# A change to a kernel

A Trainium2 kernel in raw Bass. Each change is traced through the code before it is run; then its result is given, and at the end why.

## The inputs

From the reference program:

~~~python
kernel_name = 'mk_dlrm_tower_d1_rec_r8_82cdd1'
~~~

The reference program's inputs, by name, type and shape:

~~~text
r_dense_x: float32 [2048, 128]
ids: int32 [2048, 26]
tbl_0: float32 [1250, 128]
tbl_1: float32 [1250, 128]
tbl_2: float32 [1250, 128]
tbl_3: float32 [12500, 128]
tbl_4: float32 [1250, 128]
tbl_5: float32 [12500, 128]
tbl_6: float32 [1000, 128]
tbl_7: float32 [125000, 128]
tbl_8: float32 [12500, 128]
tbl_9: float32 [12500, 128]
tbl_10: float32 [12500, 128]
tbl_11: float32 [1000, 128]
tbl_12: float32 [1000, 128]
tbl_13: float32 [1250, 128]
tbl_14: float32 [1000, 128]
tbl_15: float32 [1000, 128]
tbl_16: float32 [12500, 128]
tbl_17: float32 [1000, 128]
tbl_18: float32 [12500, 128]
tbl_19: float32 [12500, 128]
tbl_20: float32 [1250, 128]
tbl_21: float32 [1000, 128]
tbl_22: float32 [1250, 128]
tbl_23: float32 [1250, 128]
tbl_24: float32 [1000, 128]
tbl_25: float32 [1000, 128]
W_top1: float32 [479, 512]
b_top1: float32 [512]
W_top2: float32 [512, 256]
b_top2: float32 [256]
W_top3: float32 [256, 1]
~~~

## The kernel

This version passes the check below. Parts that the changes do not touch are left out, as marked.

~~~python
from contextlib import ExitStack
import concourse.bass as bass
import numpy as np
from concourse import mybir
B, D, F = 2048, 128, 27
SIZES = [1250, 1250, 1250, 12500, 1250, 12500, 1000, 125000, 12500, 12500, 12500, 1000, 1000,
         1250, 1000, 1000, 12500, 1000, 12500, 12500, 1250, 1000, 1250, 1250, 1000, 1000]
P = 128
NB, TL, Q, G = 8, 2, 4, 32
C = B // NB
ROWS = 125
NT = 10
RESIDENT = sorted(range(26), key=lambda f: SIZES[f])[:NT]
CHUNKS = [SIZES[f] // ROWS for f in RESIDENT]
FIRST = [sum(CHUNKS[:j]) for j in range(NT + 1)]
KCH = FIRST[NT]
WIDE = 4
LEAD = 3
SLOTS = 3
GATHERED = [f for f in range(26) if f not in RESIDENT]
NG = len(GATHERED)
ORDER = RESIDENT + GATHERED + [26]
STAGES, UNIT = 5, 8 * D
# ... lines 24 to 29 stand in the diff
PAIRS = F * (F - 1) // 2
ZI, ZD = 9, 13
ZROWS = ZI * ZD
ZC = PAIRS // ZROWS
KROWS = [ZROWS] * (ZC - 1) + [ZROWS + 1, D]
# ... lines 35 to 38 left out
def w1_order():
    def row(a, b):
        a, b = min(a, b), max(a, b)
        return a * (F - 1) - a * (a - 1) // 2 + b - a - 1
    rows = [row(ORDER[r // F], ORDER[r % F]) for r in pair_rows()]
    return np.array(rows)
def build(nc, dense_t, row_ids, col_ids, tables, w1, w2, b2, w3, y):
# ... lines 46 to 51 stand in the diff
        def ps(name, shape, dt=fp32):
            return ctx.enter_context(nc.psum_tensor(name, shape, dt))
        def sem(name):
            return ctx.enter_context(nc.semaphore(name))
        ident = sb("ident", [P, P])
        ones = sb("ones", [P, 1])
        rowid = {n: sb(f"rowid{n}", [P, n]) for n in sorted(set(CHUNKS))}
        ids_all = sb("ids_all", [P, NB, TL, NG], i32)
        idb = sb("idb", [P, IDB, C], i32)
        ids_first = sb("ids_first", [NT, C], i32)
        ids_float = sb("ids_float", [NT, C])
# ... lines 63 to 68 stand in the diff
        et = sb("et", [P, TL, P // 2, F, 2])
        shared = nc.sbuf_base
        zc = sb("zc", [P, F, TL * G])
        z_hi, z_lo = (sb(n, [P, ZC, C], f32r) for n in ("z_hi", "z_lo"))
        h1_place = nc.sbuf_base
        h1_hi, h1_lo = (sb(n, [P, H1 // P, C], f32r) for n in ("h1_hi", "h1_lo"))
        z = nc.alloc_sbuf_tensor_at("z", [P, ZC, C], fp32, offset=h1_place)
        late_place = h1_place + H1 // P * C * 4
# ... lines 77 to 82 stand in the diff
        w2_hi, w2_lo = (sb(n, [P, H1 // P, H2], f32r) for n in ("w2_hi", "w2_lo"))
        w3s = sb("w3s", [P, H2 // P])
        b2s = sb("b2s", [P, H2 // P])
        ones_r = sb("ones_r", [P, 1], f32r)
        ys = sb("ys", [1, C])
        ring_t = [ps(f"ring_t{i}", [P, 512]) for i in range(2)]
# ... lines 89 to 102 stand in the diff
            return mlp[:, o * C:(o + 1) * C]
        def unit_slots(i):
            j, c, n = TABLE_UNITS[i]
            first = 8 * ((j + (1 if c else 0)) % SLOTS)
            return onehot[0:ROWS, first:first + n, :]
# ... lines 108 to 121 left out
        banks_cleared, ones_rounded = sem("banks_cleared"), sem("ones_rounded")
        numbers_ready, bias_row_ready = sem("numbers_ready"), sem("bias_row_ready")
        ids0_loaded, ids_loaded = sem("ids0_loaded"), sem("ids_loaded")
        ids_first_loaded, ids_float_ready, ids_spread = sem("ids_first_loaded"), sem("ids_float_ready"), sem("ids_spread")
# ... lines 126 to 129 left out
        hi_ready = sem("hi_ready")
        lo_ready = sem("lo_ready")
        onehot_ready = sem("onehot_ready")
        onehot_used = sem("onehot_used")
        picked_copied = sem("picked_copied")
        rows_transposed, transposed_copied = sem("rows_transposed"), sem("transposed_copied")
        products_ready, products_copied = sem("products_ready"), sem("products_copied")
        dense_hi_ready, dense_lo_ready = sem("dense_hi_ready"), sem("dense_lo_ready")
        z_hi_ready, z_lo_ready = ([sem(f"{n}{k}") for k in range(ZC)] for n in ("z_hi_ready", "z_lo_ready"))
        h1_hi_ready, h1_lo_ready = sem("h1_hi_ready"), sem("h1_lo_ready")
        scratch_written = sem("scratch_written")
        z_loaded = [sem(f"z_loaded{k}") for k in range(ZC)]
# ... lines 142 to 147 stand in the diff
        PAIR = NT // 2
        TU = (NG + 3) // 4
        TSIZE = [min(4, NG - 4 * u) for u in range(TU)]
        GS = 16
        GU = G // GS
# ... lines 153 to 160 stand in the diff
        def g_use(b, t, u):
            return b * (TL * GU) + t * GU + u
        def early(n, depth):
            return isinstance(n, int) and n < depth
        def turn(b, j):
            return (TURNS_FIRST if early(b, 1) else TURNS).get(j)
# ... lines 167 to 184 stand in the diff
            src = bass.AP(scratch.tensor, base + (28 * ZI * k + 1) * C, [[28 * C, n], [C, ZD], [1, C]])
            queue.dma_start(z[0:n * ZD, k, :], src).then_inc(z_loaded[k], 16)
            if k == ZC - 1:
                src = bass.AP(scratch.tensor, base + 14 * C, [[28 * C, ZD], [1, C]])
                queue.dma_start(z[ZROWS - ZD:ZROWS, k, :], src).then_inc(z_loaded[k], 16)
        block = ctx.enter_context(nc.Block())
        @block.sync
        def _(sp):
            def load_dense(b):
                sp.dma_start(dense_x[:, :], dense_t[:, bass.ds(b * C, C)]).then_inc(dense_loaded, 16)
            def load_idb(b, j):
                sp.dma_start(idb[:, j % IDB, :], col_ids[j, bass.ds(b * C, C)].partition_broadcast(P)).then_inc(idb_loaded[j % IDB], 16)
# ... lines 197 to 203 stand in the diff
                src = tables[RESIDENT[j]].rearrange("(p c) d -> p (c d)", c=CHUNKS[j])
                for rows_ in (slice(0, 112), slice(112, ROWS)):
                    sp.dma_start(stage[rows_, i % STAGES, 0:n * D],
                                 src[rows_, c * D:(c + n) * D]).then_inc(unit_loaded[i % STAGES], 16)
            def load_weights():
# ... lines 209 to 223 left out
                sp.dma_start(b2s[:, :], b2).then_inc(weights_loaded, 16)
            sp.dma_start(ids_all[:, 0, :, :], row_ids[:, 0]).then_inc(ids0_loaded, 16)
            sp.dma_start(ids_first[:, :], col_ids[:, 0:C]).then_inc(ids_first_loaded, 16)
            for i in range(STAGES):
                load_unit(i)
            load_dense(0)
            sp.dma_start(ids_all[:, 1:NB, :, :], row_ids[:, 1:NB]).then_inc(ids_loaded, 16)
            for i in range(STAGES, NU):
                load_unit(i)
# ... lines 233 to 254 stand in the diff
                    load_idb(b, j)
            def late_idb(b, tables_):
                for j in tables_:
                    sp.wait_ge(onehot_ready, b * NU + UNITS_UPTO[j - IDB])
                    load_idb(b, j)
            def next_dense(b):
                sp.wait_ge(dense_copied, b)
                sp.wait_ge(dense_hi_ready, b)
                sp.wait_ge(dense_lo_ready, b)
                load_dense(b)
            def block_transfers(b):
                early_idb(b + 1)
                if early(b, 1):
# ... lines 268 to 274 stand in the diff
                    store_y(b - 1)
# ... lines 276 to 284 stand in the diff
        @block.gpsimd
        def _(pool):
            def gather(b, t):
                for k, f in enumerate(GATHERED):
                    if k % 4 == 0 and b > 0:
                        pool.wait_ge(rows_transposed, (b - 1) * TL * TU + t * TU + k // 4 + 1)
# ... lines 291 to 307 left out
                    gather(b, t)
        @block.tensor
        def _(pe):
            def spread_ids(j):
                if j >= 2:
# ... lines 313 to 339 stand in the diff
                if not early(n, 2):
                    pe.wait_ge(transposed_copied, n - 1)
                for f in range(4 * u, 4 * u + TSIZE[u]):
                    last = nc.tensor.transpose(ring_t[(t * TU + u) % 2][:, (f % 4) * P:(f % 4 + 1) * P],
                                               rows[:, t, f, :], ident[:, :])
                last.then_inc(rows_transposed, 1)
            def products(b, t, u, half):
                if half == 0:
                    pe.wait_ge(transposed_copied, transposed(b, t))
                    if (t, u) == (0, 0):
                        pe.wait_ge(picked_copied, (b + 1) * PAIR)
                        pe.wait_ge(dense_copied, b + 1)
                    if t == 1:
                        pe.wait_ge(products_copied, g_use(b, 0, u) + 1)
                    elif not early(b, 1):
                        pe.wait_ge(products_copied, g_use(b - 1, 1, u) + 1)
                for k in range(half * GS // 2, (half + 1) * GS // 2):
                    for q in range(Q):
                        s = q * G + GS * u + k
                        one = et[:, t, s // 2, :, s % 2]
                        last = nc.tensor.matmul(gram[u][32 * q:32 * q + F, k * F:(k + 1) * F],
                                                one, one[:, 0:F], start=True, stop=True)
                if half == 1:
                    last.then_inc(products_ready, 1)
            def times(out, w_hi, w_lo, x_hi, x_lo, start, stop):
                nc.tensor.matmul(out, w_hi, x_lo, start=start, stop=False)
# ... lines 366 to 372 stand in the diff
                pe.wait_ge(dense_lo_ready, b + 1)
            def layer1(b, o, i):
                k = (i - 1) % (ZC + 1)
                n, cols = KROWS[k], slice(o * P, (o + 1) * P)
# ... lines 377 to 386 stand in the diff
                    last.then_inc(l1_full, 1)
            def layer2(b, o, i):
# ... lines 389 to 396 stand in the diff
                last = times(l2_out(b, o), w2_hi[:, i, cols], w2_lo[:, i, cols],
                             h1_hi[:, i, :], h1_lo[:, i, :], i == 0, i == H1 // P - 1)
                if i == H1 // P - 1:
                    last.then_inc(l2_full, 1)
            L1_TERMS, L2_TERMS = L1_UNITS * (ZC + 1), L2_UNITS * (H1 // P)
            def mlp_terms(b, first, n):
                for k in range(first, first + n):
                    if k < L1_TERMS:
                        layer1(b, k // (ZC + 1), k % (ZC + 1))
                    else:
                        layer2(b, (k - L1_TERMS) // (H1 // P), (k - L1_TERMS) % (H1 // P))
            def layer3(b):
                if last_block(b):
                    pe.wait_ge(y_ready, b)
                    for i in range(H2 // P):
                        pe.wait_ge(h2_ready, b * L2_UNITS + i + 1)
                        last = nc.tensor.matmul(l3_bank[:, 0:C], w3s[:, i:i + 1], h2[:, i, :],
# ... lines 414 to 428 stand in the diff
                if behind:
# ... lines 430 to 464 stand in the diff
            layer3(NB - 1)
        @block.scalar
        def _(act):
            def copy_picked(b, jj):
                act.wait_ge(onehot_used, b * NU + UNITS_UPTO[2 * jj + 1])
                src = ring_m[jj % 2][:, :].rearrange("d (h q t g e) -> d h q t g e", h=2, q=Q, t=TL, e=2)
                for t in range(TL):
                    out = et[:, t, :, 2 * jj:2 * jj + 2, :].rearrange("d (q g) f e -> d f q g e", q=Q)
                    last = nc.scalar.copy(out, src[:, :, :, t, :, :])
                last.then_inc(picked_copied, 1)
            def copy_transposed(b, t, u):
                act.wait_ge(rows_transposed, (b * TL + t) * TU + u + 1)
                nf = TSIZE[u]
                nc.scalar.copy(feature(t, NT + 4 * u, nf),
                               ring_t[(t * TU + u) % 2][:, 0:nf * P].rearrange("d (f s e) -> d f s e", f=nf, e=2)).then_inc(transposed_copied, 1)
            def table_hi(i):
                j, c, n = TABLE_UNITS[i]
# ... lines 482 to 487 stand in the diff
                if part < 2:
                    for c in (2 * part, 2 * part + 1):
                        n = KROWS[c]
                        last = nc.scalar.copy(w1_hi[0:n, c, :], stage[0:n, i % STAGES, (c % 2) * H1:(c % 2 + 1) * H1])
                else:
                    last = nc.scalar.copy(w2_hi[:, :, :].rearrange("p k n -> p (k n)"), stage[:, i % STAGES, :])
                last.then_inc(hi_ready, 1)
# ... lines 495 to 505 stand in the diff
                for k in range(ZC):
                    act.wait_ge(z_loaded[k], (b + 1) * ZDMAS[k] * 16)
                    nc.scalar.copy(z_hi[0:ZROWS, k, :], z[0:ZROWS, k, :]).then_inc(z_hi_ready[k], 1)
            def round_dense(b):
                act.wait_ge(dense_loaded, (b + 1) * 16)
                if not early(b, 1):
                    act.wait_ge(l1_full, b * L1_UNITS)
                nc.scalar.copy(dense_hi[:, :], dense_x[:, :]).then_inc(dense_hi_ready, 1)
            def relu1(b, o):
                act.wait_ge(l1_full, b * L1_UNITS + o + 1)
                if o == 0 and not early(b, 1):
                    act.wait_ge(l2_full, b * L2_UNITS)
# ... lines 518 to 525 stand in the diff
                    act.wait_ge(y_stored, b * 16)
                nc.scalar.copy(ys[0:1, :], l3_bank[:, 0:C]).then_inc(y_ready, 1)
            def copy_dense(b):
                act.wait_ge(dense_loaded, (b + 1) * 16)
                if not early(b, 1):
                    act.wait_ge(products_ready, b * TL * GU)
                nc.scalar.copy(et[:, :, :, F - 1, :].rearrange("d t (q g) e -> d q t g e", q=Q),
                               dense_x[:, :].rearrange("d (q t g e) -> d q t g e", q=Q, t=TL, e=2)).then_inc(dense_copied, 1)
            def step(b, j):
                if j == 2:
                    copy_dense(b)
                if turn(b, j):
                    copy_transposed(b, *turn(b, j))
                if j == Z_STEP and not early(b, 1):
                    round_z(b - 1)
                if j % 2 == 1:
# ... lines 542 to 590 stand in the diff
                table_hi(i)
                if i >= LEAD:
                    step(0, i - LEAD)
            round_dense(0)
# ... lines 595 to 612 stand in the diff
        def _(dve):
            def compare(b, i):
                j, c, n = TABLE_UNITS[i]
                if c == 0 and early(b, 1):
                    dve.wait_ge(ids_spread, j + 1)
                elif c == 0:
                    dve.wait_ge(idb_loaded[j % IDB], ((b - 1) * (NT // IDB) + j // IDB + 1) * 16)
                if not (early(b, 1) and i == [unit_slots_first(k) for k in range(NU)].index(unit_slots_first(i))):
                    dve.wait_ge(onehot_used, unit_used_before(b, i))
                first = sum(m for m in rowid if m < CHUNKS[j]) + c
# ... lines 623 to 625 left out
                nc.vector.tensor_tensor(unit_slots(i).rearrange("p n (s r) -> p n s r", r=WIDE), ids, row,
                                        ALU.is_equal).then_inc(onehot_ready, 1)
            def compare_table(b, j):
                for i in range(NU):
                    if TABLE_UNITS[i][0] == j:
                        compare(b, i)
            def dense_rest(b):
# ... lines 633 to 665 stand in the diff
                if part < 2:
                    for c in (2 * part, 2 * part + 1):
                        n = KROWS[c]
                        last = nc.vector.tensor_tensor(w1_lo[0:n, c, :], stage[0:n, i % STAGES, (c % 2) * H1:(c % 2 + 1) * H1],
                                                       w1_hi[0:n, c, :].bitcast(fp32), ALU.subtract)
                else:
                    w2_parts = (x[:, :, :].rearrange("p k n -> p (k n)") for x in (w2_lo, w2_hi))
                    last = nc.vector.tensor_tensor(next(w2_parts), stage[:, i % STAGES, :], next(w2_parts).bitcast(fp32), ALU.subtract)
# ... lines 674 to 686 left out
            for i in range(NU):
# ... lines 688 to 690 left out
                if 1 <= i < NT:
                    compare_table(0, i)
            dense_rest(0)
            for j in range(SLOTS):
# ... lines 695 to 723 stand in the diff
    import concourse.bacc as _bacc
    from concourse.bass_utils import run_bass_kernel_spmd as _run
    nc = _bacc.Bacc("TRN2", target_bir_lowering=False, num_devices=1)
    arrays, args = {}, {}
# ... lines 728 to 745 left out
~~~

## The check

Each version is built for the chip and then run in the instruction-level simulator with its race detector on. The run must end, and the outputs must be finite and agree with the reference within bounds. A version can fail by a data race, a semaphore race, a deadlock, NaN or inf, wrong values, a read of memory that it has not written, or a refusal by the build. The simulator fills memory that was never written with NaN and refuses most reads of bytes that still belong to an earlier tile.

## Change 1, to the kernel above

~~~diff
--- before.py
+++ after.py
@@ -24,6 +24,9 @@
 TABLE_UNITS = [(j, c, min(8, CHUNKS[j] - c)) for j in range(NT) for c in range(0, CHUNKS[j], 8)]
 UNITS_UPTO = [sum(1 for u in TABLE_UNITS if u[0] <= j) for j in range(NT)]
 NU = len(TABLE_UNITS)
+HALF_BANKS = [(i, h) for i, u in enumerate(TABLE_UNITS) for h in range((u[2] + 3) // 4)]
+LO_UPTO = [sum(1 for i, h in HALF_BANKS if i <= k) for k in range(NU)]
+NL = len(HALF_BANKS)
 W_UNITS = 3
 IDB = 5
 H1, H2 = 512, 256
@@ -46,6 +49,7 @@
     fp32, f32r, i32 = mybir.dt.float32, mybir.dt.float32r, mybir.dt.int32
     ALU, ACT = mybir.AluOpType, mybir.ActivationFunctionType
     scratch = nc.dram_tensor("scratch", (F * F, C), fp32, kind="Internal").ap()
+    scratch_last = nc.dram_tensor("scratch_last", (TL, Q, F * F, G), fp32, kind="Internal").ap()
     with ExitStack() as ctx:
         def sb(name, shape, dt=fp32):
             return ctx.enter_context(nc.sbuf_tensor(name, shape, dt))
@@ -63,6 +67,7 @@
         numbers_first = sb("numbers_first", [P, sum(sorted(set(CHUNKS))), WIDE])
         tab_hi = sb("tab_hi", [P, KCH, D], f32r)
         tab_lo = sb("tab_lo", [P, KCH, D], f32r)
+        onehot_place = nc.sbuf_base
         onehot = sb("onehot", [P, SLOTS * 8, C], f32r)
         rows = sb("rows", [P, TL, NG, D])
         dense_x = sb("dense_x", [P, C])
@@ -77,6 +82,10 @@
         h2 = nc.alloc_sbuf_tensor_at("h2", [P, H2 // P, C], fp32, offset=late_place)
         terms_hi, terms_lo = (nc.alloc_sbuf_tensor_at(n, [P, C], f32r, offset=late_place + (H2 // P + k) * C * 4)
                               for k, n in enumerate(("terms_hi", "terms_lo")))
+        z_last = nc.alloc_sbuf_tensor_at("z_last", [P, ZC, C], fp32, offset=onehot_place + 2 * 8 * C * 4)
+        h2_late = nc.alloc_sbuf_tensor_at("h2_late", [P, H2 // P, C], fp32, offset=onehot_place + 8 * C * 4)
+        late_hi, late_lo = (nc.alloc_sbuf_tensor_at(n, [P, C], f32r, offset=onehot_place + (8 + H2 // P + k) * C * 4)
+                            for k, n in enumerate(("late_hi", "late_lo")))
         stage = nc.alloc_sbuf_tensor_at("stage", [P, STAGES, UNIT], fp32, offset=shared)
         dense_hi, dense_lo = (sb(n, [P, C], f32r) for n in ("dense_hi", "dense_lo"))
         w1_hi, w1_lo = (sb(n, [P, ZC + 1, H1], f32r) for n in ("w1_hi", "w1_lo"))
@@ -89,14 +98,19 @@
         ring_m = [ps(f"ring_m{i}", [P, 512]) for i in range(2)]
         gram = [ps(f"gram{i}", [P, 512]) for i in range(2)]
         mlp = ps("mlp", [P, 512])
-        numbers = ps("numbers", [P, sum(rowid), WIDE])
+        spare = ps("spare", [P, 512])
+        numbers = spare[:, 0:sum(rowid) * WIDE].rearrange("p (n r) -> p n r", r=WIDE)
         l3_bank = mlp[0:1, :]
         def last_block(b):
             return isinstance(b, int) and b == NB - 1
         L1_UNITS, L2_UNITS = H1 // P, H2 // P
         def l1_out(b, o):
-            banks = [ring_m[1], ring_m[0], *(ring_t if last_block(b) else (ring_m[1], ring_m[0]))]
+            banks = [ring_m[1], ring_m[0], *ring_t] if last_block(b) else [ring_m[1], mlp, ring_m[1], ring_t[0]]
             return banks[o][:, 0:C]
+        def h2_of(b):
+            return h2_late if isinstance(b, int) and b == NB - 2 else h2
+        def terms_of(b):
+            return (late_hi, late_lo) if isinstance(b, int) and b == NB - 2 else (terms_hi, terms_lo)
         def l2_out(b, o):
             if last_block(b):
                 return gram[o][:, 0:C]
@@ -142,6 +156,9 @@
         l1_full = sem("l1_full")
         ones_set, h2_summed, terms_hi_ready = sem("ones_set"), sem("h2_summed"), sem("terms_hi_ready")
         h2_scaled, terms_ready = sem("h2_scaled"), sem("terms_ready")
+        hi_spread = sem("hi_spread")
+        last_written = [sem(f"last_written{t}_{n}") for t, n in ((0, "sp"), (1, "sp"), (1, "act"))]
+        last_loaded = [sem(f"last_loaded{k}") for k in range(ZC)]
         l2_full, h2_ready = sem("l2_full"), sem("h2_ready")
         l3_full, y_ready = sem("l3_full"), sem("y_ready")
         y_stored = sem("y_stored")
@@ -153,8 +170,10 @@
         ZDMAS = [1, 1, 2]
         STEPS = NT
         Z_STEP = 6
-        TURNS = {1: (0, 0), 3: (0, 1), 5: (0, 2), 7: (0, 3), 8: (1, 0), 9: (1, 1)}
-        TURNS_FIRST = {2: (0, 0), 4: (0, 1), 6: (0, 2), 7: (0, 3), 8: (1, 0), 9: (1, 1)}
+        AHEAD = 4
+        TURNS = {4: (0, 0), 5: (0, 1), 7: (0, 2), 9: (0, 3)}
+        TURNS_FIRST = {4: (0, 0), 5: (0, 1), 7: (0, 2), 8: (0, 3)}
+        NEXT_CHUNKS = [0, 2, 2, 2, 2, 2, 3, 3]
         gathered = [[sem(f"gathered{t}_{u}") for u in range(TU)] for t in range(TL)]
         def transposed(b, t):
             return (b * TL + t + 1) * TU
@@ -167,18 +186,36 @@
         def weight_unit(part):
             return NU + 1 + part
         def ids_over_partitions(b, j):
-            return gram[j % 2][:, 0:C] if early(b, 1) else idb[:, j % IDB, :]
+            if early(b, 1):
+                return spare[:, C:2 * C] if j % 2 else mlp[:, 0:C]
+            return idb[:, j % IDB, :]
+        def half_bank(i, h):
+            j, c, n = TABLE_UNITS[i]
+            first, m = FIRST[j] + c + 4 * h, min(4, n - 4 * h)
+            return slice(first, first + m), slice(4 * h * D, (4 * h + m) * D), gram[h][0:ROWS, 0:m * D]
         def products_in(t, u):
             return gram[u][:, 0:GS * F].rearrange("p (s j) -> p j s", j=F)
-        def products_out(t, u):
+        zc_last = zc[:, :, :].rearrange("p j s -> p (j s)").rearrange("p (t j s) -> p t j s", t=TL, j=F)
+        def products_out(b, t, u):
+            if last_block(b):
+                return zc_last[:, t, :, GS * u:GS * (u + 1)]
             return zc[:, :, t * G + GS * u:t * G + GS * (u + 1)]
-        def on_sp(b, t, q):
-            return not last_block(b) or t == 0 or q < Q // 2
-        def store_products(queue, b, t, q):
-            first, n = (t * G, G) if last_block(b) else (0, TL * G)
-            c = q * TL * G + first
-            queue.dma_start(scratch.rearrange("(i j) c -> i j c", j=F)[:, :, c:c + n],
-                            zc[32 * q:32 * q + F, :, first:first + n]).then_inc(scratch_written, 16)
+        def store_products(queue, q):
+            c = q * TL * G
+            queue.dma_start(scratch.rearrange("(i j) c -> i j c", j=F)[:, :, c:c + TL * G],
+                            zc[32 * q:32 * q + F, :, :]).then_inc(scratch_written, 16)
+        def store_last(queue, t, q, written):
+            queue.dma_start(scratch_last[t, q].rearrange("(i j) s -> i (j s)", j=F),
+                            zc_last[32 * q:32 * q + F, t].rearrange("p j s -> p (j s)")).then_inc(written, 16)
+        def load_last(queue, t, q, k):
+            base = scratch_last[t, q].offset
+            n = min(ZI, F - 1 - ZI * k)
+            c = q * TL * G + t * G
+            src = bass.AP(scratch_last.tensor, base + (28 * ZI * k + 1) * G, [[28 * G, n], [G, ZD], [1, G]])
+            queue.dma_start(z_last[0:n * ZD, k, c:c + G], src).then_inc(last_loaded[k], 16)
+            if k == ZC - 1:
+                src = bass.AP(scratch_last.tensor, base + 14 * G, [[28 * G, ZD], [1, G]])
+                queue.dma_start(z_last[ZROWS - ZD:ZROWS, k, c:c + G], src).then_inc(last_loaded[k], 16)
         def load_z(queue, k):
             base = scratch[0:1, :].offset
             n = min(ZI, F - 1 - ZI * k)
@@ -197,7 +234,7 @@
             def stage_free(i):
                 if i >= STAGES:
                     sp.wait_ge(hi_ready, min(NU, i - STAGES + 1))
-                    sp.wait_ge(lo_ready, min(NU, i - STAGES + 1))
+                    sp.wait_ge(lo_ready, LO_UPTO[min(NU - 1, i - STAGES)])
             def load_unit(i):
                 j, c, n = TABLE_UNITS[i]
                 stage_free(i)
@@ -233,22 +270,36 @@
             def store_y(b):
                 sp.wait_ge(y_ready, b + 1)
                 sp.dma_start(y[bass.ds(b * C, C), :].rearrange("s o -> o s"), ys[:, :]).then_inc(y_stored, 16)
-            def write_products(b, t):
-                sp.wait_ge(products_copied, g_use(b, t, GU - 1) + 1)
+            def write_products(b):
+                sp.wait_ge(products_copied, g_use(b, TL - 1, GU - 1) + 1)
                 for q in range(Q):
-                    if on_sp(b, t, q):
-                        store_products(sp, b, t, q)
+                    store_products(sp, q)
+            def last_exchange():
+                sp.wait_ge(products_copied, g_use(NB - 1, 0, GU - 1) + 1)
+                for q in range(Q):
+                    store_last(sp, 0, q, last_written[0])
+                sp.wait_ge(onehot_used, (NB - 1) * NU + UNITS_UPTO[NT - 2])
+                sp.wait_ge(last_written[0], Q * 16)
+                for k in range(ZC):
+                    for q in range(Q):
+                        load_last(sp, 0, q, k)
+                sp.wait_ge(products_copied, NB * TL * GU)
+                for q in range(Q // 2):
+                    store_last(sp, 1, q, last_written[1])
+                sp.wait_ge(last_written[1], Q // 2 * 16)
+                for k in range(ZC):
+                    for q in range(Q // 2):
+                        load_last(sp, 1, q, k)
             def read_z(b):
                 if early(b, 1):
                     sp.wait_ge(hi_ready, NU + W_UNITS)
-                    sp.wait_ge(lo_ready, NU + W_UNITS)
+                    sp.wait_ge(lo_ready, NL + W_UNITS)
                     sp.wait_ge(bias_row_ready, 2)
                 else:
                     sp.wait_ge(l2_full, b * L2_UNITS)
-                sp.wait_ge(scratch_written, (b + (TL if last_block(b) else 1)) * Q * 16)
+                sp.wait_ge(scratch_written, (b + 1) * Q * 16)
                 for k in range(ZC):
-                    if not (last_block(b) and k == ZC - 1):
-                        load_z(sp, k)
+                    load_z(sp, k)
             def early_idb(b):
                 for j in range(IDB):
                     sp.wait_ge(onehot_ready, (b - 1) * NU + UNITS_UPTO[NT - IDB + j])
@@ -268,7 +319,7 @@
                     load_weights()
                 late_idb(b + 1, range(IDB, IDB + SLOTS))
                 next_dense(b + 1)
-                write_products(b, TL - 1)
+                write_products(b)
                 late_idb(b + 1, range(IDB + SLOTS, NT))
                 read_z(b)
                 if not early(b, 1):
@@ -276,9 +327,7 @@
             block_transfers(0)
             with sp.Fori(1, NB - 1) as b:
                 block_transfers(b)
-            for t in range(TL):
-                write_products(NB - 1, t)
-            read_z(NB - 1)
+            last_exchange()
             store_y(NB - 2)
             store_y(NB - 1)
             sp.wait_ge(y_stored, NB * 16)
@@ -313,27 +362,32 @@
                     pe.wait_ge(onehot_ready, UNITS_UPTO[j - 2])
                 nc.tensor.matmul(ids_over_partitions(0, j), ident[0:NT, j:j + 1].broadcast_to([NT, P]), ids_float[:, :],
                                  start=True, stop=True).then_inc(ids_spread, 1)
-            def pick_rows(b, j):
-                if early(b, 1) and j + 2 < NT:
-                    spread_ids(j + 2)
-                if j == 0 and not early(b, 1):
-                    pe.wait_ge(picked_copied, b * PAIR)
-                if j % 2 == 0 and j >= 4:
-                    pe.wait_ge(picked_copied, b * PAIR + j // 2 - 1)
-                if early(b, 1):
-                    pe.wait_ge(hi_ready, UNITS_UPTO[j])
-                    pe.wait_ge(lo_ready, UNITS_UPTO[j])
+            def pick_chunks(b, j, first, n):
+                if first == 0:
+                    if early(b, 1) and j + 2 < NT:
+                        spread_ids(j + 2)
+                    if j == 0 and not early(b, 1):
+                        pe.wait_ge(picked_copied, b * PAIR)
+                    if j % 2 == 0 and j >= 4:
+                        pe.wait_ge(picked_copied, b * PAIR + j // 2 - 1)
+                    if early(b, 1):
+                        pe.wait_ge(hi_ready, UNITS_UPTO[j])
+                        pe.wait_ge(lo_ready, LO_UPTO[UNITS_UPTO[j] - 1])
                 out = ring_m[(j // 2) % 2][:, (j % 2) * C:(j % 2 + 1) * C]
-                for i, (unit, c, n) in enumerate(TABLE_UNITS):
+                for i, (unit, c, m) in enumerate(TABLE_UNITS):
                     if unit != j:
                         continue
-                    pe.wait_ge(onehot_ready, b * NU + i + 1)
                     chosen = unit_slots(i)
-                    for k in range(c, c + n):
+                    for k in range(max(c, first), min(c + m, first + n)):
+                        if k == c:
+                            pe.wait_ge(onehot_ready, b * NU + i + 1)
                         nc.tensor.matmul(out, tab_hi[0:ROWS, FIRST[j] + k, :], chosen[:, k - c, :], start=(k == 0), stop=False)
                         last = nc.tensor.matmul(out, tab_lo[0:ROWS, FIRST[j] + k, :], chosen[:, k - c, :],
                                                 start=False, stop=(k == CHUNKS[j] - 1))
-                    last.then_inc(onehot_used, 1)
+                        if k == c + m - 1:
+                            last.then_inc(onehot_used, 1)
+            def pick_rows(b, j):
+                pick_chunks(b, j, 0, CHUNKS[j])
             def transpose_rows(b, t, u):
                 pe.wait_ge(gathered[t][u], (b + 1) * TSIZE[u] * 16)
                 n = (b * TL + t) * TU + u
@@ -366,7 +420,7 @@
                 nc.tensor.matmul(out, w_lo, x_hi, start=False, stop=False)
                 return nc.tensor.matmul(out, w_hi, x_hi, start=False, stop=stop)
             def wait_for_layer1(b):
-                pe.wait_ge(lo_ready, NU + W_UNITS)
+                pe.wait_ge(lo_ready, NL + W_UNITS)
                 pe.wait_ge(bias_row_ready, 2)
                 wait_for_dense(b)
             def wait_for_dense(b):
@@ -377,10 +431,14 @@
                 if o == 0 and k < ZC:
                     pe.wait_ge(z_lo_ready[k], b + 1)
                 if i == 0 and not last_block(b):
-                    if o < 2:
-                        pe.wait_ge(picked_copied, (b + 1) * PAIR + PAIR - 1 + o)
-                    else:
-                        pe.wait_ge(h1_lo_ready, b * L1_UNITS + o - 1)
+                    if o == 0:
+                        pe.wait_ge(picked_copied, (b + 1) * PAIR + PAIR - 1)
+                    elif o == 1 and not early(b, 1):
+                        pe.wait_ge(y_ready, b)
+                    elif o == 2:
+                        pe.wait_ge(h1_lo_ready, b * L1_UNITS + 1)
+                    elif o == 3:
+                        pe.wait_ge(transposed_copied, transposed(b + 1, 1) - 1)
                 x_hi, x_lo = (z_hi[0:n, k, :], z_lo[0:n, k, :]) if k < ZC else (dense_hi[:, :], dense_lo[:, :])
                 last = times(l1_out(b, o), w1_hi[0:n, k, cols], w1_lo[0:n, k, cols], x_hi, x_lo, i == 0, i == ZC)
                 if i == ZC:
@@ -389,8 +447,8 @@
                 if (o, i) == (0, 0):
                     if last_block(b):
                         pe.wait_ge(products_copied, NB * TL * GU)
-                    elif not early(b, 1):
-                        pe.wait_ge(y_ready, b)
+                    else:
+                        pe.wait_ge(h1_lo_ready, b * L1_UNITS + 2)
                 if o == 0:
                     pe.wait_ge(h1_lo_ready, b * L1_UNITS + i + 1)
                 cols = slice(o * P, (o + 1) * P)
@@ -414,15 +472,16 @@
                                                 start=(i == 0), stop=(i == H2 // P - 1))
                 else:
                     pe.wait_ge(terms_ready, b + 1)
-                    nc.tensor.matmul(l3_bank[:, 0:C], ones_r[:, :], terms_lo[:, :], start=True, stop=False)
-                    last = nc.tensor.matmul(l3_bank[:, 0:C], ones_r[:, :], terms_hi[:, :], start=False, stop=True)
+                    hi, lo = terms_of(b)
+                    nc.tensor.matmul(l3_bank[:, 0:C], ones_r[:, :], lo[:, :], start=True, stop=False)
+                    last = nc.tensor.matmul(l3_bank[:, 0:C], ones_r[:, :], hi[:, :], start=False, stop=True)
                 last.then_inc(l3_full, 1)
             pe.wait_ge(banks_cleared, len(gram))
             pe.wait_ge(ones_rounded, 1)
             pe.wait_ge(consts_ready, 1 + len(rowid))
             def one_block(b):
                 behind = not early(b, 1)
-                for j in range(1, STEPS):
+                for j in range(AHEAD, STEPS):
                     if turn(b, j):
                         transpose_rows(b, *turn(b, j))
                     pick_rows(b, j)
@@ -430,35 +489,40 @@
                     wait_for_layer1(b - 1)
                 dealt = 0
                 for n in range(2 * TL * GU):
-                    if n == 2 or n == 3 and not last_block(b):
+                    if not last_block(b):
+                        for c in range(sum(NEXT_CHUNKS[:n]), sum(NEXT_CHUNKS[:n + 1])):
+                            pick_chunks(b + 1, c // 8, c % 8, 1)
+                        share = 3
+                    else:
+                        share = [3, 3, 3, 3, 4, 0, 0, 0][n]
+                    if behind:
+                        mlp_terms(b - 1, dealt, share)
+                        dealt += share
+                    products(b, n // (2 * GU), n // 2 % GU, n % 2)
+                    if n < TU:
                         transpose_rows(b, 1, n)
-                    if n == 4 and last_block(b):
-                        transpose_rows(b, 1, 3)
-                    if behind and not (last_block(b) and n > 4):
-                        mlp_terms(b - 1, dealt, 3)
-                        dealt += 3
-                    products(b, n // (2 * GU), n // 2 % GU, n % 2)
                 if last_block(b):
                     mlp_terms(b - 1, dealt, L1_TERMS + L2_TERMS - dealt)
-                    wait_for_dense(b)
-                    for o in range(L1_UNITS):
-                        layer1(b, o, 0)
                 else:
-                    pick_rows(b + 1, 0)
-                if behind:
-                    layer3(b - 1)
+                    for j in range(2, AHEAD):
+                        pick_rows(b + 1, j)
+                    if behind:
+                        layer3(b - 1)
             pe.wait_ge(ids_float_ready, 1)
             for j in range(2):
                 spread_ids(j)
-            pick_rows(0, 0)
+            for j in range(AHEAD):
+                pick_rows(0, j)
             one_block(0)
             pe.wait_ge(weights_loaded, 2 * 16)
             with pe.Fori(1, NB - 1) as b:
                 one_block(b)
             one_block(NB - 1)
-            for i in range(1, ZC + 1):
+            wait_for_dense(NB - 1)
+            for i in range(ZC + 1):
                 for o in range(H1 // P):
                     layer1(NB - 1, o, i)
+            layer3(NB - 2)
             for i in range(H1 // P):
                 for o in range(L2_UNITS):
                     layer2(NB - 1, o, i)
@@ -482,6 +546,14 @@
                 act.wait_ge(unit_loaded[i % STAGES], 32 * (i // STAGES + 1))
                 nc.scalar.copy(tab_hi[0:ROWS, FIRST[j] + c:FIRST[j] + c + n, :].rearrange("p c d -> p (c d)"),
                                stage[0:ROWS, i % STAGES, 0:n * D]).then_inc(hi_ready, 1)
+                for k, (unit, h) in enumerate(HALF_BANKS):
+                    if unit == i:
+                        chunks, cols, bank = half_bank(i, h)
+                        if i == 0:
+                            act.wait_ge(banks_cleared, len(gram))
+                        else:
+                            act.wait_ge(lo_ready, HALF_BANKS.index((i - 1, h)) + 1)
+                        nc.scalar.copy(bank.bitcast(f32r), stage[0:ROWS, i % STAGES, cols]).then_inc(hi_spread, 1)
             def weight_hi(part):
                 i = weight_unit(part)
                 act.wait_ge(unit_loaded[i % STAGES], 32 * (i // STAGES + 1))
@@ -495,11 +567,11 @@
             def copy_products(b, t, u):
                 if (t, u) == (0, 0):
                     if early(b, 1):
-                        act.wait_ge(lo_ready, NU)
+                        act.wait_ge(lo_ready, NL)
                     else:
                         act.wait_ge(scratch_written, b * Q * 16)
                 act.wait_ge(products_ready, g_use(b, t, u) + 1)
-                nc.scalar.copy(products_out(t, u), products_in(t, u)).then_inc(products_copied, 1)
+                nc.scalar.copy(products_out(b, t, u), products_in(t, u)).then_inc(products_copied, 1)
             def round_z(b):
                 if not early(b, 1):
                     act.wait_ge(l1_full, b * L1_UNITS)
@@ -518,8 +590,8 @@
                 nc.scalar.activation(h1_hi[:, o, :], l1_out(b, o), ACT.Relu).then_inc(h1_hi_ready, 1)
             def relu2(b):
                 for o in range(L2_UNITS):
-                    act.wait_ge(l2_full, (b + 1) * L2_UNITS)
-                    nc.scalar.activation(h2[:, o, :], l2_out(b, o), ACT.Relu, bias=b2s[:, o:o + 1]).then_inc(h2_ready, 1)
+                    act.wait_ge(l2_full, b * L2_UNITS + o + 1 if last_block(b) else (b + 1) * L2_UNITS)
+                    nc.scalar.activation(h2_of(b)[:, o, :], l2_out(b, o), ACT.Relu, bias=b2s[:, o:o + 1]).then_inc(h2_ready, 1)
             def copy_y(b):
                 act.wait_ge(l3_full, b + 1)
                 if not early(b, 1):
@@ -542,49 +614,46 @@
                     copy_picked(b, j // 2)
             def finish(b):
                 behind = not early(b, 1)
+                copy_transposed(b, 1, 0)
                 if behind:
                     relu1(b - 1, 0)
+                copy_products(b, 0, 0)
+                copy_transposed(b, 1, 1)
+                if behind:
+                    relu1(b - 1, 1)
                 copy_transposed(b, 1, 2)
-                copy_products(b, 0, 0)
+                if behind:
+                    relu1(b - 1, 2)
+                copy_products(b, 0, 1)
                 copy_transposed(b, 1, 3)
                 if behind:
-                    relu1(b - 1, 1)
-                    relu1(b - 1, 2)
-                copy_products(b, 0, 1)
-                if behind:
                     relu1(b - 1, 3)
-                    round_dense(b)
+                else:
+                    weight_hi(0)
                 copy_products(b, 1, 0)
                 if behind:
+                    round_dense(b)
+                else:
+                    weight_hi(1)
+                if behind and not last_block(b):
                     relu2(b - 1)
                 copy_products(b, 1, 1)
-                if behind:
-                    copy_y(b - 1)
-            def last_transfers(b):
+                if not behind:
+                    weight_hi(2)
+                if not last_block(b):
+                    for j in range(1, AHEAD):
+                        step(b + 1, j)
+                    if behind:
+                        copy_y(b - 1)
+            def last_exchange():
                 act.wait_ge(products_copied, NB * TL * GU)
-                for q in range(Q):
-                    if not on_sp(b, TL - 1, q):
-                        store_products(act, b, TL - 1, q)
-            def last_z(b):
-                act.wait_ge(l2_full, b * L2_UNITS)
-                act.wait_ge(scratch_written, (b + TL) * Q * 16)
-                load_z(act, ZC - 1)
-            def finish_last(b):
-                relu1(b - 1, 0)
-                copy_transposed(b, 1, 2)
-                copy_products(b, 0, 0)
-                relu1(b - 1, 1)
-                relu1(b - 1, 2)
-                copy_products(b, 0, 1)
-                copy_transposed(b, 1, 3)
-                copy_products(b, 1, 0)
-                copy_products(b, 1, 1)
-                last_transfers(b)
-                relu1(b - 1, 3)
-                round_dense(b)
-                relu2(b - 1)
-                last_z(b)
-                copy_y(b - 1)
+                for q in range(Q // 2, Q):
+                    store_last(act, 1, q, last_written[2])
+                act.wait_ge(onehot_used, NB * NU)
+                act.wait_ge(last_written[2], Q // 2 * 16)
+                for k in range(ZC):
+                    for q in range(Q // 2, Q):
+                        load_last(act, 1, q, k)
             act.wait_ge(ids_first_loaded, 16)
             nc.scalar.copy(ids_float[:, :], ids_first[:, :]).then_inc(ids_float_ready, 1)
             for i in range(NU):
@@ -595,18 +664,19 @@
             for j in range(NU - LEAD, NT):
                 step(0, j)
             finish(0)
-            for part in range(W_UNITS):
-                weight_hi(part)
             act.wait_ge(weights_loaded, 2 * 16)
             with act.Fori(1, NB - 1) as b:
-                for j in range(STEPS):
+                for j in range(AHEAD, STEPS):
                     step(b, j)
                 finish(b)
-            for j in range(STEPS):
+            for j in range(AHEAD, STEPS):
                 step(NB - 1, j)
-            finish_last(NB - 1)
+            finish(NB - 1)
+            last_exchange()
+            relu2(NB - 2)
             for o in range(L1_UNITS):
                 relu1(NB - 1, o)
+            copy_y(NB - 2)
             relu2(NB - 1)
             copy_y(NB - 1)
         @block.vector
@@ -633,33 +703,39 @@
                 dve.wait_ge(dense_hi_ready, b + 1)
                 nc.vector.tensor_tensor(dense_lo[:, :], dense_x[:, :], dense_hi[:, :].bitcast(fp32),
                                         ALU.subtract).then_inc(dense_lo_ready, 1)
-            def round_z(b, k):
-                dve.wait_ge(z_loaded[k], (b + 1) * ZDMAS[k] * 16)
-                nc.vector.tensor_copy(z_hi[0:ZROWS, k, :], z[0:ZROWS, k, :]).then_inc(z_hi_ready[k], 1)
+            def round_last_z(k):
+                dve.wait_ge(last_loaded[k], TL * Q * ZDMAS[k] * 16)
+                nc.vector.tensor_copy(z_hi[0:ZROWS, k, :], z_last[0:ZROWS, k, :]).then_inc(z_hi_ready[k], 1)
             def z_rest(b, k):
                 dve.wait_ge(z_hi_ready[k], b + 1)
-                nc.vector.tensor_tensor(z_lo[0:ZROWS, k, :], z[0:ZROWS, k, :], z_hi[0:ZROWS, k, :].bitcast(fp32),
+                whole = (z_last if last_block(b) else z)[0:ZROWS, k, :]
+                nc.vector.tensor_tensor(z_lo[0:ZROWS, k, :], whole, z_hi[0:ZROWS, k, :].bitcast(fp32),
                                         ALU.subtract).then_inc(z_lo_ready[k], 1)
             def h1_rest(b, o):
                 dve.wait_ge(h1_hi_ready, b * L1_UNITS + o + 1)
                 nc.vector.scalar_tensor_tensor(h1_lo[:, o, :], l1_out(b, o), 0.0, h1_hi[:, o, :].bitcast(fp32),
                                                ALU.max, ALU.subtract).then_inc(h1_lo_ready, 1)
             def layer3_terms(b):
+                h2, (hi, lo) = h2_of(b), terms_of(b)
+                if isinstance(b, int):
+                    dve.wait_ge(onehot_used, NB * NU)
                 dve.wait_ge(h2_ready, (b + 1) * L2_UNITS)
                 nc.vector.tensor_scalar(h2[:, 0, :], h2[:, 0, :], w3s[:, 0:1], None, ALU.mult).then_inc(h2_scaled, 1)
                 dve.wait_ge(h2_scaled, b + 1)
                 nc.vector.scalar_tensor_tensor(h2[:, 0, :], h2[:, 1, :], w3s[:, 1:2], h2[:, 0, :],
                                                ALU.mult, ALU.add).then_inc(h2_summed, 1)
                 dve.wait_ge(h2_summed, b + 1)
-                nc.vector.tensor_copy(terms_hi[:, :], h2[:, 0, :]).then_inc(terms_hi_ready, 1)
+                nc.vector.tensor_copy(hi[:, :], h2[:, 0, :]).then_inc(terms_hi_ready, 1)
                 dve.wait_ge(terms_hi_ready, b + 1)
-                nc.vector.tensor_tensor(terms_lo[:, :], h2[:, 0, :], terms_hi[:, :].bitcast(fp32),
+                nc.vector.tensor_tensor(lo[:, :], h2[:, 0, :], hi[:, :].bitcast(fp32),
                                         ALU.subtract).then_inc(terms_ready, 1)
             def table_lo(i):
-                j, c, n = TABLE_UNITS[i]
-                dve.wait_ge(hi_ready, i + 1)
-                hi, lo = (x[0:ROWS, FIRST[j] + c:FIRST[j] + c + n, :].rearrange("p c d -> p (c d)") for x in (tab_hi, tab_lo))
-                nc.vector.tensor_tensor(lo, stage[0:ROWS, i % STAGES, 0:n * D], hi.bitcast(fp32), ALU.subtract).then_inc(lo_ready, 1)
+                for k, (unit, h) in enumerate(HALF_BANKS):
+                    if unit == i:
+                        chunks, cols, bank = half_bank(i, h)
+                        dve.wait_ge(hi_spread, k + 1)
+                        nc.vector.tensor_tensor(tab_lo[0:ROWS, chunks, :].rearrange("p c d -> p (c d)"),
+                                                stage[0:ROWS, i % STAGES, cols], bank, ALU.subtract).then_inc(lo_ready, 1)
             def weight_lo(part):
                 i = weight_unit(part)
                 dve.wait_ge(hi_ready, NU + part + 1)
@@ -695,29 +771,32 @@
                 compare_table(1, j)
             for part in range(W_UNITS):
                 weight_lo(part)
-            dve.wait_ge(lo_ready, NU + W_UNITS)
+            dve.wait_ge(lo_ready, NL + W_UNITS)
             nc.vector.memset(z_hi[:, ZC - 1, :].bitcast(fp32), 1.0).then_inc(bias_row_ready, 1)
             nc.vector.memset(z_lo[:, ZC - 1, :].bitcast(fp32), 0.0).then_inc(bias_row_ready, 1)
+            compare_table(1, SLOTS)
             def rest_of_block(b, ahead):
-                for j in range(SLOTS, NT):
-                    if j == NT - 1:
-                        for k in range(ZC):
-                            z_rest(b - 1, k)
+                for j in range(AHEAD, NT):
                     compare_table(b, j)
+                for k in range(ZC):
+                    z_rest(b - 1, k)
                 for j in range(SLOTS) if ahead else ():
                     compare_table(b + 1, j)
                     h1_rest(b - 1, j)
                 for o in range(SLOTS if ahead else 0, L1_UNITS):
                     h1_rest(b - 1, o)
                 dense_rest(b)
-                layer3_terms(b - 1)
+                if ahead:
+                    compare_table(b + 1, SLOTS)
+                    layer3_terms(b - 1)
             dve.wait_ge(weights_loaded, 2 * 16)
             with dve.Fori(1, NB - 1) as b:
                 rest_of_block(b, True)
             rest_of_block(NB - 1, False)
             for k in range(ZC):
-                round_z(NB - 1, k)
+                round_last_z(k)
                 z_rest(NB - 1, k)
+            layer3_terms(NB - 2)
             for o in range(L1_UNITS):
                 h1_rest(NB - 1, o)
 def kernel(**inputs):
~~~

### Trace

1. Hunks in order.
 - Constants: `HALF_BANKS`, `LO_UPTO`, `NL`. The nine 1000-row tables have 8 chunks and the tenth has 10, so NU = 11, NL = 21, KCH = 82.
 - Memory: `scratch_last` in DRAM; `z_last`, `h2_late`, `late_hi`, `late_lo` over `onehot`; `spare` holds `numbers`.
 - Banks: layer 1 outputs move to ring_m[1], mlp, ring_m[1], ring_t[0].
 - Semaphores: `hi_spread`, `last_written`, `last_loaded`.
 - Schedule: `AHEAD`, `TURNS`, `NEXT_CHUNKS`. Ids now go to mlp/spare and table halves go through gram.
 - SP: `stage_free`, `write_products`, `last_exchange`, `read_z`.
 - PE: `pick_chunks`, the `layer1`/`layer2` waits, the loop in `one_block`, the tail.
 - ACT: gram copies in `table_hi`, `relu2`, `finish`, `last_exchange`, the tail.
 - DVE: `round_last_z`, `layer3_terms`, `table_lo`, the order of compares, the tail.

2. PSUM space: ring_t 2, ring_m 2, gram 2, mlp, spare make 8 banks. `numbers` takes (8+10)*4 = 72 columns and the odd ids take columns 256..511, so the bytes are disjoint. The bank is shared, though. The writer of `numbers` and the choice of `row` in `compare` are in lines left out, so whether a DVE access could coincide with a PE spread is not shown.

3. Table halves. Can ACT overwrite gram[h] before DVE reads it? ACT waits `lo_ready` at `HALF_BANKS.index((i - 1, h)) + 1`. Unit 10 has only h = 0, and (9,0) exists. DVE waits `hi_spread` k+1. The subtraction has one PSUM input and one SBUF input, and writes to PSUM are 4 bytes wide. The initial memset is covered by `banks_cleared`. `stage_free` waits `LO_UPTO`, which follows both ACT reads of the stage. PE writes gram only after pick 9 waited lo_ready 21.

4. Start-up cycle? To reach table_lo(i-1), DVE needs compare(i-2), so spread(i-2), issued at PE pick i-4. That needs pick i-5, whose picked-copy demand is at most step i-8, while ACT has already finished step i-4. At i = 10 ACT's step 7 needs transpose index 2, which waits for one copied transpose, done at step 4. No cycle appears.

5. Weight staging beside products: zc takes bytes 0..6911 of `shared`, while the weights use slots 2, 3, 4 from byte 8192. `weight_hi` moved between product copies is therefore disjoint. z and z_hi overlay these slots only after hi_ready NU+3 and lo_ready NL+3, which `read_z` and the memset wait for.

6. Steady block b, PE. Shares of 3 terms: layer 1 is terms 0..15, layer 2 is 16..23.
 - o=0 writes ring_m[1] after picked_copied 5b+4, so pair 3 is copied.
 - Next-block tables 0 and 1 write ring_m[0], which no non-last layer 1 unit uses any more; j=0 waits (b+1)*5. Their two groups follow each other, so `start` spoils no open sum.
 - o=1 (term 4) writes mlp after `y_ready`; layer 2 writes mlp after h1_lo_ready +2, so both readers of o=1 have finished.
 - o=2 waits h1_lo_ready +1.
 - o=3 (term 12, n=4) waits transposed_copied 8b+7, i.e. through (1,2), the last user of ring_t[0]; its transpose was issued at n=2.
 - The next transpose into ring_t[0], and tables 2,3 into ring_m[1], come after term 19, which waited for all four h1_lo.

7. Block deadlock? ACT `finish` takes transpose 0 (end of n=0), relu 0 (term 3, n=1), products 0 (n=1), transpose 1, relu 1 (term 7), transpose 2, relu 2 (term 11), products (0,1), transpose 3, relu 3 (term 15). Term 8 at n=2 needs h1_rest 0, behind compare(b+1,0), whose slot was freed by pick (b,9). Chunks sum to 0,2,4,6,8,10,13,16; table 1 is first needed at n=5, after compare(b+1,1). compare(b+1,3) needs slot 0 free, so table 0 used, complete at n=4. `relu2` needs term 23 at n=7, issued before the products that ACT takes next. Every wait looks backward.

8. ACT steps 1..3 of b+1 inside `finish(b)`: `copy_picked` writes et after copy_products(b,1,1), hence after every read of et. `copy_dense` needs dense b+1; SP loads it after dense_hi/lo of b, both issued earlier, and after compares (b+1,0..2). SP's load of idb 9 waits compare(b+1,4), first in the next DVE block, and for its slot that compare needs only table 1 used. `read_z(b)` then follows, before step 6 needs it.

9. Last exchange. zc_last is 2*27*32 = 1728 elements, equal to zc's row. Stores are contiguous per feature, and loads use row stride G with starts 28*9*k+1, as the larger form did. z_last lies in slot 2; SP waits for table 8 used, ACT waits NB*NU. last_loaded[k] receives (4+2+2)*ZDMAS[k]*16, matching `TL * Q * ZDMAS[k] * 16`. Each reader queue waits the full counts of its own writes, as the Trainium skill's DMA page requires for dependent transfers. zc reuse waits scratch_written 7*4*16.

10. DVE `round_last_z` has no l1_full wait. Can it overwrite z_hi during layer1(6)? h1_rest(6,3) precedes it and waits h1_hi_ready, which follows l1_full 28. Its z_hi_ready increment comes after DVE saw ACT's seventh.

11. h2_late and late terms take slot 1, 4096 bytes. ACT waited onehot_used NB*NU before `relu2(NB - 2)`. The integer tests select the late buffers only for block 6, which never comes from the loop. PE layer3(6) writes mlp after terms_ready 7, hence after relu2(6) read it; copy_y(6) precedes relu2(7), and layer3(7) waits y_ready 7.

12. `relu2(7)` for o=0 now starts at l2_full 15 while PE may run o=1, i=3. h2[:,0] overlays h1_lo[:,0], read only at i=0; the live read is h1_lo[:,3]. The Trainium skill's TensorE page says matmuls complete in program order, so the i=0 reads are over. gram[0] and gram[1] are separate banks; products were copied before layer 2.

13. Layer 1 of the last block: ring_m banks are free by picked_copied 40 and earlier h1_lo waits, ring_t[1] by transposed_copied 64, waited by products of t=1.

14. Weighing. No printed line gives a fault. The riskiest new access is `relu2`'s early write of h2 over h1_lo, closed by the i-outer order of layer 2. The remaining doubt is the shared `spare` bank at start-up, whose DVE side is left out. The forecast is that the version passes.

Verdict before the run: it passes the check (chance of passing: 77 in 100).

### Result

The version failed with a data race.

~~~text
PsumBankConflict: PSUM bank conflict (core 0): PE WRITE(spare) and the earlier DVE WRITE(spare) both use PSUM bank 7, partitions 0-31, and nothing orders them: the earlier instruction is DVE instruction #8 and engine PE is only synchronized with DVE instructions through #4.
Prior Instruction I-3419 : DVE TensorCopy out=[dt.float32@spare_set+32:[[512, 128], [1, 40]]] in=[dt.float32@rowid10_set:[[10, 128], [1, 10], [0, 4]]]  update:S[numbers_ready]++1
Current Instruction I-1158 :  PE Matmult out=[dt.float32@spare_set+256:[[512, 128], [1, 256]]] in=[dt.float32@ids_float_set:[[256, 10], [1, 256]], dt.float32@ident_set+1:[[128, 10], [0, 128]]] start_tensor_calc=True stop_tensor_calc=True tile_size=(32, 128) tile_position=(0, 0)  update:S[ids_spread]++1
~~~

## Trying a fix

Step 2 saw the shared bank but left this pair open. The prior instruction, DVE's TensorCopy of `rowid10`, writes `spare` from column 32 (8*4); the current PE matmul, `spread_ids(1)`, writes from column 256. The bytes differ, the bank does not. PE has followed DVE only through #4, the copy is #8, and no printed PE wait names `numbers_ready`. Change 1 set this off by moving odd ids from `gram[1]` to `spare[:, C:2 * C]`. The first spread into `spare` must follow the number copies. Their full semaphore count is in no printed line, so `spread_ids(1)` should use a bank idle at start-up, `ring_t[0]`. `spread_ids(3)` already waits for `onehot_ready` 2, after the copies if, as is likely, they precede the compares. `mlp` shows no such partner.

~~~diff
--- before.py
+++ after.py
@@ -188,4 +188,6 @@
         def ids_over_partitions(b, j):
             if early(b, 1):
+                if j == 1:
+                    return ring_t[0][:, 0:C]
                 return spare[:, C:2 * C] if j % 2 else mlp[:, 0:C]
             return idb[:, j % IDB, :]
~~~

Table 1's ids no longer touch `spare`, and odd spreads from 3 on follow the compare of table 1. The first transpose into `ring_t[0]` comes at step 4, after PE has waited for `onehot_ready` 4, so the DVE read of those ids is over. No wait or space is added. The remaining risks are that the left-out number copies stand later than assumed, or that this early stop hid another fault. Chance of passing: 77 in 100.

The patched version passed the check.

The run confirms that moving table 1's ids to `ring_t[0]` clears the report; the patched version was not run on a chip. The patch cures the fault. That `spread_ids(3)` comes after the number copies rests on a guess at left-out lines, which the passing run bears out. It adds no wait, and gives up only the use of `spare` for one table. Another place would be a PE wait for `onehot_ready` 1 before `spread_ids(1)`, on the same guess.

## Why change 1 failed

The deciding rule is stated by both the message and the Trainium skill's PSUM page: order accesses by PSUM bank and quadrant, not by address. Before the change `numbers` had a bank of its own and the spreads used `gram`, whose clearing PE awaited.

On a chip, where the two overlap in time, the skill gives `PSUM_COLLISION`, status 1004, and a mostly dropped VectorE write, so comparison numbers could be lost. Its measurement of a TensorE write against a VectorE write comes from one host only. This kernel was not run on a chip.

The trace in hindsight. Step 2 went wrong. It found that "The bank is shared, though", then left the question because the DVE side "is not shown", and step 14 wrongly ranked it below `relu2`'s early write and forecast a pass.

The copies into `numbers` are indeed left out, but the PE side is printed. The waits ahead of `spread_ids(1)` are `banks_cleared`, `ones_rounded`, `consts_ready` and, for ACT's conversion of ids, `ids_float_ready`. The unchanged `consts_ready` count of `1 + len(rowid)`, 3, likely stands for `ident` and the two `rowid` tiles. A bank with a second user and no printed wait for the first was the fault to follow.

The recounts of 72 columns, 21 halves and `l2_full` 15 hold.

To carry over. When two PSUM tensors are merged into one bank, list every engine that touches either and require an order between each cross-engine pair that touches the same 32-partition quadrant, the set-up writes included, even where the columns are disjoint.
